# A change to a kernel

A Trainium2 kernel in Tile for eight cores. Each change is traced through the code before it is run; then its result is given, and at the end why.

## The reference

~~~python
import numpy as np
import jax
import jax.numpy as jnp
def _softmax(x, axis=-1):
    return jax.nn.softmax(x, axis=axis)
def _gelu(x):
    return jax.nn.gelu(x, approximate=True)
def _silu(x):
    return jax.nn.silu(x)
def _sigmoid(x):
    return jax.nn.sigmoid(x)
def _layernorm(x, axis=-1, eps=1e-05):
    m = jnp.mean(x, axis=axis, keepdims=True)
    v = jnp.var(x, axis=axis, keepdims=True)
    return (x - m) / jnp.sqrt(v + eps)
def _scatter_add(tgt, idx, src, axis=0):
    return tgt.at[idx].add(src)
def _segment_sum(src, seg, n):
    return jax.ops.segment_sum(src, seg, n)
kernel_name = 'mk_prb_d1_jaxref_r8_9a3f7e'
def setup_float32(seed: int=0):
    np.random.seed(seed)
    _w = jnp.asarray
    def _L0_attn_setup():
        import jax, jax.numpy as jnp
        import numpy as np
        B, S, E, H = (4, 256, 128, 16)
        D = E // H
        def _split_heads(x):
            b, s, _ = x.shape
            return x.reshape(b, s, H, D).transpose(0, 2, 1, 3)
        key = jax.random.key(0)
        ks = jax.random.split(key, 6)
        scale = 1.0 / np.sqrt(E)
        return {'inputs': jax.random.normal(ks[0], (B, S, E), dtype=jnp.float32), 'Wq': jax.random.normal(ks[1], (E, E), dtype=jnp.float32) * scale, 'bq': jnp.zeros((E,), dtype=jnp.float32), 'Wk': jax.random.normal(ks[2], (E, E), dtype=jnp.float32) * scale, 'bk': jnp.zeros((E,), dtype=jnp.float32), 'Wv': jax.random.normal(ks[3], (E, E), dtype=jnp.float32) * scale, 'bv': jnp.zeros((E,), dtype=jnp.float32), 'Wo': jax.random.normal(ks[4], (E, E), dtype=jnp.float32) * scale, 'bo': jnp.zeros((E,), dtype=jnp.float32)}
    _L0_attn_in = _L0_attn_setup()
    def _L0_ffn_setup():
        import jax, jax.numpy as jnp
        import numpy as np
        TOP_K = 2
        key = jax.random.key(0)
        k0, k1, k2, k3, k4 = jax.random.split(key, 5)
        B, S, D, H, E = (4, 256, 128, 256, 8)
        x = jax.random.normal(k0, (B, S, D), dtype=jnp.float32)
        router_w = jax.random.normal(k1, (E, D), dtype=jnp.float32) * D ** (-0.5)
        w_gate = jax.random.normal(k2, (E, D, H), dtype=jnp.float32) * D ** (-0.5)
        w_up = jax.random.normal(k3, (E, D, H), dtype=jnp.float32) * D ** (-0.5)
        w_down = jax.random.normal(k4, (E, H, D), dtype=jnp.float32) * H ** (-0.5)
        return {'x': x, 'router_w': router_w, 'w_gate': w_gate, 'w_up': w_up, 'w_down': w_down}
    _L0_ffn_in = _L0_ffn_setup()
    _d = {'L0_attn_inputs': _L0_attn_in['inputs'], 'L0_attn_Wq': _L0_attn_in['Wq'], 'L0_attn_bq': _L0_attn_in['bq'], 'L0_attn_Wk': _L0_attn_in['Wk'], 'L0_attn_bk': _L0_attn_in['bk'], 'L0_attn_Wv': _L0_attn_in['Wv'], 'L0_attn_bv': _L0_attn_in['bv'], 'L0_attn_Wo': _L0_attn_in['Wo'], 'L0_attn_bo': _L0_attn_in['bo'], 'L0_ffn_router_w': _L0_ffn_in['router_w'], 'L0_ffn_w_gate': _L0_ffn_in['w_gate'], 'L0_ffn_w_up': _L0_ffn_in['w_up'], 'L0_ffn_w_down': _L0_ffn_in['w_down']}
    _x0 = _d['L0_attn_inputs']
    _d['L0_attn_inputs'] = jax.random.normal(jax.random.fold_in(jax.random.key(0), 1), (4, 1024, 128), dtype=_x0.dtype)
    del _x0
    return _d
def reference_float32(L0_attn_inputs, L0_attn_Wq, L0_attn_bq, L0_attn_Wk, L0_attn_bk, L0_attn_Wv, L0_attn_bv, L0_attn_Wo, L0_attn_bo, L0_ffn_router_w, L0_ffn_w_gate, L0_ffn_w_up, L0_ffn_w_down):
    def _L0_attn_ref(inputs, Wq, bq, Wk, bk, Wv, bv, Wo, bo):
        import jax, jax.numpy as jnp
        import numpy as np
        B, S, E, H = (4, 256, 128, 16)
        D = E // H
        def _split_heads(x):
            b, s, _ = x.shape
            return x.reshape(b, s, H, D).transpose(0, 2, 1, 3)
        q = _split_heads(inputs @ Wq + bq)
        k = _split_heads(inputs @ Wk + bk)
        v = _split_heads(inputs @ Wv + bv)
        inv_sqrt_d = jnp.float32(1.0) / jnp.sqrt(jnp.float32(D))
        scores = jnp.einsum('bhqd,bhkd->bhqk', q, k) * inv_sqrt_d
        weights = jax.nn.softmax(scores, axis=-1)
        attn = jnp.einsum('bhqk,bhkd->bhqd', weights, v)
        attn = attn.transpose(0, 2, 1, 3).reshape(inputs.shape[0], -1, E)
        return attn @ Wo + bo
    def _L0_ffn_ref(x, router_w, w_gate, w_up, w_down):
        import jax, jax.numpy as jnp
        import numpy as np
        TOP_K = 2
        B, S, D = x.shape
        E = router_w.shape[0]
        xt = x.reshape(-1, D)
        logits = xt @ router_w.T
        topk_vals, topk_idx = jax.lax.top_k(logits, TOP_K)
        g = jax.nn.sigmoid(topk_vals)
        g = g / (g.sum(axis=-1, keepdims=True) + 1e-10)
        out = jnp.zeros_like(xt)
        for e in range(E):
            ge = jnp.sum(jnp.where(topk_idx == e, g, jnp.zeros_like(g)), axis=-1)
            h = jax.nn.silu(xt @ w_gate[e]) * (xt @ w_up[e])
            out = out + ge[:, None] * (h @ w_down[e])
        return out.reshape(B, S, D)
    x = L0_attn_inputs
    xn = _layernorm(x, axis=-1)
    x = x + _L0_attn_ref(xn, L0_attn_Wq, L0_attn_bq, L0_attn_Wk, L0_attn_bk, L0_attn_Wv, L0_attn_bv, L0_attn_Wo, L0_attn_bo) + _L0_ffn_ref(xn, L0_ffn_router_w, L0_ffn_w_gate, L0_ffn_w_up, L0_ffn_w_down)
    return x
_drawn_inputs = setup_float32
def setup_float32(seed=0):
    import zlib
    import numpy as np
    out = dict(_drawn_inputs(seed))
    spreads = {'L0_attn_bq': (0.0, 0.8),
     'L0_attn_bk': (0.0, 0.8),
     'L0_attn_bv': (0.0, 0.1),
     'L0_attn_bo': (0.0, 0.1)}
    factors = {}
    for name, (base, spread) in spreads.items():
        noise = np.random.default_rng([zlib.crc32(name.encode()), seed]).standard_normal(out[name].shape)
        drawn = base * np.exp(spread * noise) if base else spread * noise
        out[name] = jnp.asarray(drawn.astype(out[name].dtype))
    for name, factor in factors.items():
        out[name] = (out[name] * factor).astype(out[name].dtype)
    return out
def setup_inputs():
    return {k: jnp.asarray(v).astype(jnp.bfloat16) for k, v in setup_float32(0).items()}
def reference(**inputs):
    out = reference_float32(**{k: v.astype(jnp.float32) for k, v in inputs.items()})
    return jax.tree.map(lambda v: v.astype(jnp.bfloat16), out)
~~~

## The kernel

This version passes the check below. Lines that stand in the diff are not repeated here, as marked.

~~~python
import concourse.bass as bass
from concourse import mybir
from concourse.libnrt import (
    PhysicalAddress,
    get_dma_mask_from_physical,
    logical_to_physical_core_id,
)
F32 = mybir.dt.float32
BF16 = mybir.dt.bfloat16
I32 = mybir.dt.int32
ALU = mybir.AluOpType
ACT = mybir.ActivationFunctionType
AX = mybir.AxisListType
SAFE_SCORE = 70.0
def input_shard_spec():
    return {"L0_attn_inputs": (("core_a", "core_b"), None, None)}
def kernel(tc, ins, outs):
    nc = tc.nc
    out = outs[0]
    x_in = ins["L0_attn_inputs"]
    Wq, Wk, Wv, Wo = (ins["L0_attn_" + n] for n in ("Wq", "Wk", "Wv", "Wo"))
    bq, bk, bv, bo = (ins["L0_attn_" + n] for n in ("bq", "bk", "bv", "bo"))
    rw, wg, wu, wd = (ins["L0_ffn_" + n] for n in ("router_w", "w_gate", "w_up", "w_down"))
    PE, DVE, POOL, SP, ACTE = (
        mybir.EngineType.PE,
        mybir.EngineType.DVE,
        mybir.EngineType.Pool,
        mybir.EngineType.SP,
        mybir.EngineType.Activation,
    )
# ... lines 31 to 40 stand in the diff
        x_sb = cp.tile([128, 2, 4, 128], BF16, name="x_sb")
        xv = x_in[0].rearrange("(h p j) d -> h p j d", h=2, p=128, j=4)
        nc.sync.dma_start(out=x_sb[:, 0], in_=xv[0])
        nc.sync.dma_start(out=x_sb[:, 1], in_=xv[1])
# ... lines 45 to 53 stand in the diff
        nc.sync.dma_start(out=wvo[:, 0], in_=Wv[:, :])
# ... lines 55 to 77 stand in the diff
        ident = cp.tile([128, 128], BF16, name="ident")
        nc.gpsimd.memset(ident[:], 1.0)
        nc.gpsimd.affine_select(
# ... lines 81 to 95 stand in the diff
            out=blk[:], in_=blk[:], compare_op=ALU.is_ge, fill=0.0,
            base=0, pattern=[[-8, 16]], channel_multiplier=1,
        )
        nc.gpsimd.affine_select(
# ... lines 100 to 107 stand in the diff
        for i in range(8):
            nc.vector.bn_stats(out=stats[:, i], in_=x_sb[:, i // 4, i % 4])
        for i in range(8):
# ... lines 111 to 213 stand in the diff
                nc.tensor.matmul(
                    w[:, j * 128 : (j + 1) * 128], lhsT=xnT[:, h, j * 128 : (j + 1) * 128], rhs=wvo[:, 0],
                    start=True, stop=True,
                )
            nc.vector.tensor_tensor(
                out=vext[:, 4 * h : 4 * h + 4, :, 0:8],
                in0=w[:].rearrange("p (b h d) -> p b h d", h=16, d=8),
                in1=bvo_bc[:, 0].rearrange("p (h d) -> p h d", d=8).unsqueeze(1).to_broadcast([128, 4, 16, 8]),
                op=ALU.add,
            )
        xm = cp.tile([128, 4, 128], BF16, name="xm")
        mr = cp.tile([128, 2, 4], F32, name="mr")
        xmT = cp.tile([128, 4, 128], BF16, name="xmT")
        rwT = cp.tile([128, 8], BF16, name="rwT")
# ... lines 228 to 238 stand in the diff
            mvv = mv[:].rearrange("p (h j) s -> p h j s", h=2)
# ... lines 240 to 248 stand in the diff
            for j in range(4):
                nc.tensor.transpose(tr[:, j], xm[:, j], ident[:])
            nc.tensor.transpose(tr[:, 4, 0:8], rw_sb[:], ident[0:8, 0:8])
            nc.vector.tensor_copy(out=xmT[:], in_=tr[:, 0:4])
            nc.vector.tensor_copy(out=rwT[:], in_=tr[:, 4, 0:8])
        def logits():
            w = pw.tile([128, 5, 8], F32, name="w", tag="w")
            for j in range(4):
                nc.tensor.matmul(w[:, j], lhsT=xmT[:, j], rhs=rwT[:], start=True, stop=True)
            nc.tensor.matmul(w[:, 4], lhsT=ones[:, 0:128], rhs=rwT[:], start=True, stop=True)
            nc.vector.tensor_copy(out=lgc[:], in_=w[:])
            nc.gpsimd.tensor_tensor(
                out=mw[:], in0=mr[:, 0].unsqueeze(2).to_broadcast([128, 4, 8]),
                in1=lgc[:, 4].unsqueeze(1).to_broadcast([128, 4, 8]), op=ALU.mult,
            )
            nc.gpsimd.tensor_tensor(out=lg[:], in0=lgc[:, 0:4], in1=mw[:], op=ALU.subtract)
            nc.gpsimd.tensor_tensor(
                out=lg[:], in0=lg[:], in1=mr[:, 1].unsqueeze(2).to_broadcast([128, 4, 8]), op=ALU.mult
            )
        def top2():
            for j in range(4):
                nc.vector.max(out=mx8[:, j], in_=lg[:, j])
            nc.vector.memset(mx8[:, :, 2:8], 3.0e38)
            for j in range(4):
                nc.vector.match_replace(out=rep[:, j], in_to_replace=mx8[:, j], in_values=lg[:, j], imm_value=-3.0e38)
            nc.vector.tensor_tensor(out=sel[:], in0=rep[:], in1=lg[:], op=ALU.not_equal)
            nc.scalar.activation(th[:], lg[:], ACT.Tanh, scale=0.5)
            nc.gpsimd.tensor_scalar(out=th[:], in0=th[:], scalar1=1.0, scalar2=0.5, op0=ALU.add, op1=ALU.mult)
            nc.gpsimd.tensor_tensor(out=th[:], in0=th[:], in1=sel[:], op=ALU.mult)
        def gates():
            nc.vector.reduce_sum(out=gs[:], in_=th[:], axis=AX.X)
            nc.vector.tensor_scalar_add(gs[:], gs[:], 1e-10)
            nc.vector.reciprocal(gs[:], gs[:])
            nc.vector.tensor_scalar(out=gs[:], in0=gs[:], scalar1=0.5, scalar2=None, op0=ALU.mult)
# ... lines 283 to 403 stand in the diff
                    o_ps[hf] = po.tile([128, 2, 16, 9], F32, name="o_ps", tag="o")
                for b in range(2):
# ... lines 406 to 412 stand in the diff
                        )
                        fresh = False
        def norm(hf):
            o = o_ps[hf]
            rl = hpool.tile([128, 2, 16, 1], F32, name="rl")
            nc.vector.reciprocal(rl[:], o[:, :, :, 8:9])
            nc.vector.tensor_tensor(
# ... lines 420 to 438 stand in the diff
        ov = out[:].rearrange("b (h p j) d -> p (b h) (j d)", h=2, p=128, j=4)
        def gather(cc, hf):
            mine = outb[:, 2 * hf : 2 * hf + 2].rearrange("p j d -> p (j d)")
            nc.sync.dma_start(out=ov[:, 0, hf * 256 : (hf + 1) * 256], in_=mine)
            for arm in tc.SwitchCoreId([POOL], n=128):
                base = arm.logical - arm.logical % 8
                phys = [logical_to_physical_core_id(base + k, arm.node_id_4) % 128 for k in range(8)]
                masks = [get_dma_mask_from_physical(phys[k], phys[0]) for k in range(8)]
                r = arm.logical % 8
                if r == 0:
                    if hf == 0:
                        cc.wait_entry_barrier(synchronizes=[recv[:]])
                    cc.wait_inc(cc.sems[hf], sum(m.bit_count() for m in masks[1:]), acquire=[recv[:, hf]])
                else:
                    to = PhysicalAddress.from_phys(phys[0], node_id=arm.node_id_4)
                    cc.remote_dma(
                        recv[:, hf, r], mine,
# ... lines 456 to 489 stand in the diff
~~~

## The check

Each version is built for the chip and then run in the instruction-level simulator with its race detector on. The run must end, and the outputs must be finite and agree with the reference within bounds. A version can fail by a data race, a semaphore race, a deadlock, NaN or inf, wrong values, a read of memory that it has not written, or a refusal by the build. The simulator fills memory that was never written with NaN and refuses most reads of bytes that still belong to an earlier tile. Tile gives a tile its slot at its first write; tiles of one tag take their slots in the order in which the code first writes them, while other ready work may be reordered; a deadlock over slots is found when the kernel is built. The race detector takes semaphore waits and drains, with what follows from them, as order. Queue order serves between TensorE's matmuls and transposes, except in the row-tile case below; on another engine it does not order a compute instruction's write after an earlier compute instruction's read, whatever the distance. It also counts as data races, when nothing orders them, two engines on one PSUM bank and 32-partition quadrant, reads included; two matmuls from different row tiles of one tiling mode into one bank and quadrant; and two Pool instructions in which different Q7 cores both read or both write the same 16 partitions, the cores being counted from each operand's start partition. A wait on an engine's compute instruction covers its earlier compute instructions. Most reads of SBUF or PSUM bytes last written under another tensor's name are refused, padding included.

## Change 1, to the kernel above

~~~diff
--- before.py
+++ after.py
@@ -31,10 +31,10 @@
     INV = 1.0 / (8.0**0.5)
     with (
         tc.sbuf_pool(name="const", bufs=1) as cp,
-        tc.sbuf_pool(name="pp", bufs=5) as ppool,
+        tc.sbuf_pool(name="pp", bufs=6) as ppool,
         tc.sbuf_pool(name="hp", bufs=3) as hpool,
-        tc.psum_pool(name="ps", bufs=2) as ps,
-        tc.psum_pool(name="pw", bufs=2) as pw,
+        tc.psum_pool(name="ps", bufs=3) as ps,
+        tc.psum_pool(name="pw", bufs=1) as pw,
         tc.psum_pool(name="po", bufs=1) as po,
         tc.manual_schedule(engines={PE, DVE, ACTE, SP}),
     ):
@@ -45,9 +45,9 @@
         wqk = cp.tile([128, 2, 128], BF16, name="wqk")
         nc.sync.dma_start(out=wqk[:, 0], in_=Wq[:, :])
         nc.sync.dma_start(out=wqk[:, 1], in_=Wk[:, :])
-        brow = cp.tile([1, 2, 128], BF16, name="brow")
-        nc.gpsimd.dma_start(out=brow[:, 0], in_=bq[:].unsqueeze(0))
-        nc.gpsimd.dma_start(out=brow[:, 1], in_=bk[:].unsqueeze(0))
+        bqk = cp.tile([128, 2], BF16, name="bqk")
+        nc.scalar.dma_start(out=bqk[:, 0:1], in_=bq[:].unsqueeze(1))
+        nc.scalar.dma_start(out=bqk[:, 1:2], in_=bk[:].unsqueeze(1))
         wg_sb = cp.tile([128, 8, 256], BF16, name="wg_sb")
         nc.sync.dma_start(out=wg_sb[:, 0:2], in_=wg[0:2].rearrange("e d h -> d e h"))
         wvo = cp.tile([128, 2, 128], BF16, name="wvo")
@@ -55,23 +55,10 @@
         bvo_bc = cp.tile([128, 2, 128], BF16, name="bvo_bc")
         nc.sync.dma_start(out=bvo_bc[:, 0], in_=bv[:].unsqueeze(0).to_broadcast([128, 128]))
         rw_sb = cp.tile([8, 128], BF16, name="rw_sb")
-        nc.gpsimd.dma_start(out=rw_sb[:], in_=rw[:, :])
+        nc.sync.dma_start(out=rw_sb[:], in_=rw[:, :])
         nc.sync.dma_start(out=wg_sb[:, 2:8], in_=wg[2:8].rearrange("e d h -> d e h"))
-        wu_sb = cp.tile([128, 8, 256], BF16, name="wu_sb")
-        nc.sync.dma_start(out=wu_sb[:], in_=wu[:].rearrange("e d h -> d e h"))
-        wd_sb = cp.tile([128, 8, 2, 128], BF16, name="wd_sb")
-        nc.sync.dma_start(out=wd_sb[:], in_=wd[:].rearrange("e (c p) d -> p e c d", p=128))
-        nc.sync.dma_start(out=wvo[:, 1], in_=Wo[:, :])
-        nc.sync.dma_start(out=bvo_bc[:, 1], in_=bo[:].unsqueeze(0).to_broadcast([128, 128]))
         ones = cp.tile([128, 512], BF16, name="ones")
         nc.vector.memset(ones[:], 1.0)
-        wqkp = cp.tile([128, 2, 16, 32], BF16, name="wqkp")
-        nc.vector.memset(wqkp[:], 0.0)
-        vext = cp.tile([128, 8, 16, 9], BF16, name="vext")
-        nc.vector.memset(vext[:], 1.0)
-        nmT = cp.tile([128, 3, 512], BF16, name="nmT")
-        nc.vector.memset(nmT[:], 0.0)
-        mx8 = cp.tile([128, 4, 8], F32, name="mx8")
         half = nc.partition_id(engines=[DVE]) % 2
         eps = cp.tile([128, 1], F32, name="eps")
         nc.gpsimd.memset(eps[:], 1e-5)
@@ -81,15 +68,6 @@
             out=ident[:], in_=ident[:], compare_op=ALU.is_equal, fill=0.0,
             base=0, pattern=[[-1, 128]], channel_multiplier=1,
         )
-        browp = cp.tile([1, 2, 16, 32], BF16, name="browp")
-        nc.gpsimd.memset(browp[:], 0.0)
-        nc.gpsimd.memset(browp[:, 1, :, 8:9], 1.0)
-        nc.gpsimd.tensor_copy(
-            out=browp[:, :, :, 0:8], in_=brow[:].rearrange("p t (h d) -> p t h d", d=8)
-        )
-        nc.gpsimd.tensor_copy(
-            out=wqkp[:, :, :, 0:8], in_=wqk[:].rearrange("p t (h d) -> p t h d", d=8)
-        )
         blk = cp.tile([128, 16], F32, name="blk")
         nc.gpsimd.memset(blk[:], INV)
         nc.gpsimd.affine_select(
@@ -100,8 +78,15 @@
             out=blk[:], in_=blk[:], compare_op=ALU.is_ge, fill=0.0,
             base=7, pattern=[[8, 16]], channel_multiplier=-1,
         )
+        qT = cp.tile([128, 4, 512], BF16, name="qT")
+        kT = cp.tile([128, 4, 2, 512], BF16, name="kT")
+        nc.gpsimd.memset(qT[:], 0.0)
+        nc.gpsimd.memset(kT[:], 1.0)
+        vext = cp.tile([128, 8, 16, 9], BF16, name="vext")
+        scr = cp.tile([128, 2], F32, name="scr")
+        nc.scalar.activation(scr[:, 0:1], eps[:], ACT.Sqrt)
         warm = ps.tile([128, 2, 512], F32, name="warm", tag="s")
-        for i in range(14):
+        for i in range(11):
             nc.tensor.matmul(warm[:, i % 2], lhsT=ones[:, 0:128], rhs=ones[:], start=True, stop=True)
         stats = cp.tile([128, 8, 6], F32, name="stats")
         mv = cp.tile([128, 8, 2], F32, name="mv")
@@ -111,103 +96,97 @@
             nc.vector.bn_aggr(out=mv[:, i], in_=stats[:, i])
         std = cp.tile([128, 8], F32, name="std")
         nc.scalar.activation(std[:], mv[:, :, 1], ACT.Sqrt, bias=eps[:, 0:1])
+        nc.scalar.activation(scr[:, 1:2], eps[:], ACT.Tanh)
         rstd = cp.tile([128, 8], F32, name="rstd")
         nc.vector.reciprocal(rstd[:], std[:])
         nmr = cp.tile([128, 8], F32, name="nmr")
         nc.vector.scalar_tensor_tensor(
             out=nmr[:], in0=mv[:, :, 0], scalar=-1.0, in1=rstd[:], op0=ALU.mult, op1=ALU.mult
         )
+        bcol = cp.tile([128, 2], F32, name="bcol")
+        nc.gpsimd.tensor_copy(out=bcol[:], in_=bqk[:])
         xn = cp.tile([128, 2, 4, 128], BF16, name="xn")
         for i in range(8):
-            o, a = xn[:, i // 4, i % 4], x_sb[:, i // 4, i % 4]
-            if i in (2, 6):
-                nc.scalar.activation(o, a, ACT.Identity, scale=rstd[:, i : i + 1], bias=nmr[:, i : i + 1])
-            else:
-                eng = nc.gpsimd if i in (3, 7) else nc.vector
-                eng.tensor_scalar(
-                    out=o, in0=a, scalar1=rstd[:, i : i + 1], scalar2=nmr[:, i : i + 1],
-                    op0=ALU.mult, op1=ALU.add,
-                )
-        bcol_ps = pw.tile([128, 16], F32, name="bcol_ps", tag="w")
-        bp = browp[:].rearrange("p t (s g) c -> p t s (g c)", g=4)
-        for t in range(2):
-            for s in range(4):
-                c = 4 * t + s
-                nc.tensor.matmul(bcol_ps[:, c : c + 1], lhsT=bp[:, t, s], rhs=ones[0:1, 0:1], start=True, stop=True)
-            nc.tensor.matmul(bcol_ps[:, 8 + t : 9 + t], lhsT=brow[:, t], rhs=ones[0:1, 0:1], start=True, stop=True)
-        bcol = cp.tile([128, 10], F32, name="bcol")
-        tp = pw.tile([128, 8, 128], BF16, name="tp", tag="w")
-        for i in range(8):
-            nc.tensor.transpose(tp[:, i], xn[:, i // 4, i % 4], ident[:])
-        tpv = tp[:].rearrange("p (h j) t -> p h (j t)", h=2)
+            eng = nc.gpsimd if i in (2, 5, 7) else nc.vector
+            eng.tensor_scalar(
+                out=xn[:, i // 4, i % 4], in0=x_sb[:, i // 4, i % 4], scalar1=rstd[:, i : i + 1],
+                scalar2=nmr[:, i : i + 1], op0=ALU.mult, op1=ALU.add,
+            )
+        nc.gpsimd.memset(vext[:], 1.0)
+        ab = cp.tile([128, 2], F32, name="ab")
+        nc.vector.scalar_tensor_tensor(
+            out=ab[:], in0=bcol[:], scalar=-1.0, in1=bcol[:], op0=ALU.mult, op1=ALU.max
+        )
+        tp = ps.tile([128, 2, 8, 128], BF16, name="tp", tag="s")
+        for i in (0, 1, 3, 4, 2, 6, 5, 7):
+            nc.tensor.transpose(tp[:, i // 4, i % 4], xn[:, i // 4, i % 4], ident[:])
+        tpv = tp[:, :, 0:4].rearrange("p h j t -> p h (j t)")
         xnT = cp.tile([128, 2, 512], BF16, name="xnT")
         xnTm = cp.tile([128, 512], BF16, name="xnTm")
         nc.vector.tensor_copy(out=xnTm[:], in_=tpv[:, bass.ds(half, 1)].squeeze(1))
-        nc.scalar.activation(xnT[:, 1], tpv[:, 1], ACT.Copy)
-        nc.vector.tensor_copy(out=xnT[:, 0], in_=tpv[:, 0])
-        nc.vector.tensor_copy(out=bcol[:], in_=bcol_ps[:, 0:10])
-        wp = wqkp[:].rearrange("p t (s g) c -> p t s (g c)", g=4)
-        qT = cp.tile([128, 4, 512], BF16, name="qT")
-        kT = cp.tile([128, 4, 2, 512], BF16, name="kT")
+        nc.scalar.activation(xnT[:, 0], tpv[:, 0], ACT.Copy)
+        nc.vector.tensor_copy(out=xnT[:, 1], in_=tpv[:, 1])
         cq = pw.tile([128, 512], F32, name="cq", tag="w")
+        ck = ps.tile([128, 2, 512], F32, name="ck", tag="s")
         nc.tensor.matmul(cq[:], lhsT=wqk[:, 0], rhs=xnTm[:], start=True, stop=True)
-        q0 = pw.tile([128, 512], F32, name="q0", tag="w")
-        nc.tensor.matmul(q0[:], lhsT=wp[:, 0, 0], rhs=xnTm[:], start=True, stop=True)
-        ck = ps.tile([128, 2, 512], F32, name="ck", tag="s")
-        k0 = ps.tile([128, 2, 512], F32, name="k0", tag="s")
-        for h in range(2):
+        for h in (1, 0):
             nc.tensor.matmul(ck[:, h], lhsT=wqk[:, 1], rhs=xnT[:, h], start=True, stop=True)
-        for h in range(2):
-            nc.tensor.matmul(k0[:, h], lhsT=wp[:, 1, 0], rhs=xnT[:, h], start=True, stop=True)
-        nc.scalar.activation(qT[:, 0], q0[:], ACT.Identity, bias=bcol[:, 0:1])
-        nc.scalar.activation(kT[:, 0], k0[:], ACT.Identity, bias=bcol[:, 4:5])
+        qc = cp.tile([128, 512], BF16, name="qc")
+        kc = cp.tile([128, 2, 512], BF16, name="kc")
+        nc.scalar.activation(qc[:], cq[:], ACT.Identity, bias=bcol[:, 0:1])
+        nc.scalar.activation(kc[:], ck[:], ACT.Identity, bias=bcol[:, 1:2])
         am = cp.tile([128, 2], F32, name="am")
         nc.vector.tensor_reduce(out=am[:, 0:1], in_=cq[:], axis=AX.X, op=ALU.max, apply_absolute_value=True)
         nc.vector.tensor_reduce(
             out=am[:, 1:2], in_=ck[:].rearrange("p a b -> p (a b)"), axis=AX.X, op=ALU.max,
             apply_absolute_value=True,
         )
-        ab = cp.tile([128, 2], F32, name="ab")
-        nc.vector.scalar_tensor_tensor(
-            out=ab[:], in0=bcol[:, 8:10], scalar=-1.0, in1=bcol[:, 8:10], op0=ALU.mult, op1=ALU.max
-        )
+        qv = qT[:].rearrange("(g c) s q -> g c s q", g=4)
+        kv = kT[:].rearrange("(g c) s h q -> g c s (h q)", g=4)
+        for s in range(4):
+            rows = slice(32 * s, 32 * s + 32)
+            for g in range(4):
+                r0 = 32 * s + 8 * g
+                nc.sync.dma_start(out=qT[32 * g : 32 * g + 8, s], in_=qc[r0 : r0 + 8])
+                nc.sync.dma_start(out=kT[32 * g : 32 * g + 8, s], in_=kc[r0 : r0 + 8])
+        wu_sb = cp.tile([128, 8, 256], BF16, name="wu_sb")
+        nc.sync.dma_start(out=wu_sb[:], in_=wu[:].rearrange("e d h -> d e h"))
+        wd_sb = cp.tile([128, 8, 2, 128], BF16, name="wd_sb")
+        nc.sync.dma_start(out=bvo_bc[:, 1], in_=bo[:].unsqueeze(0).to_broadcast([128, 128]))
+        nc.sync.dma_start(out=wd_sb[:], in_=wd[:].rearrange("e (c p) d -> p e c d", p=128))
+        nc.sync.dma_start(out=wvo[:, 1], in_=Wo[:, :])
         nc.vector.tensor_tensor(out=am[:], in0=am[:], in1=ab[:], op=ALU.add)
         pr = cp.tile([128, 1], F32, name="pr")
         nc.vector.tensor_tensor(out=pr[:], in0=am[:, 0:1], in1=am[:, 1:2], op=ALU.mult)
         hg = cp.tile([128, 16, 512], BF16, name="hg")
-        NF = 4
-        def wg_mm(dst, c):
-            nc.tensor.matmul(
-                dst, lhsT=wg_sb[:, c // 2, (c % 2) * 128 : (c % 2 + 1) * 128], rhs=xnTm[:], start=True, stop=True
-            )
-        fill = []
-        for c0 in range(0, NF, 2):
+        def gate_mm(c0):
             gp = ps.tile([128, 2, 512], F32, name="gp", tag="s")
-            for i in range(2):
-                wg_mm(gp[:, i], c0 + i)
+            for c in (c0, c0 + 1):
+                nc.tensor.matmul(
+                    gp[:, c - c0], lhsT=wg_sb[:, c // 2, (c % 2) * 128 : (c % 2 + 1) * 128], rhs=xnTm[:],
+                    start=True, stop=True,
+                )
+            return gp
+        def gate_tanh(gp):
             tt = hpool.tile([128, 2, 512], F32, name="tt")
             nc.scalar.activation(tt[:], gp[:], ACT.Tanh, scale=0.5)
-            fill.append((c0, gp, tt))
+            return tt
+        def gate_mul(c0, gp, tt):
+            nc.vector.scalar_tensor_tensor(
+                out=hg[:, c0 : c0 + 2], in0=tt[:], scalar=1.0, in1=gp[:], op0=ALU.add, op1=ALU.mult
+            )
+        fill0 = []
+        for c0 in (0, 2):
+            gp = gate_mm(c0)
+            fill0.append((c0, gp, gate_tanh(gp)))
         bd_ps = pw.tile([1, 16], F32, name="bd_ps", tag="w")
         nc.tensor.matmul(bd_ps[:], lhsT=pr[:], rhs=blk[:], start=True, stop=True)
         bmax = cp.tile([1, 1], F32, name="bmax")
         nc.vector.reduce_max(out=bmax[:], in_=bd_ps[:], axis=AX.X)
         okf = cp.tile([1, 1], I32, name="okf")
         nc.vector.tensor_scalar(out=okf[:], in0=bmax[:], scalar1=SAFE_SCORE, scalar2=None, op0=ALU.is_le)
-        for c0, gp, tt in fill:
-            nc.vector.scalar_tensor_tensor(
-                out=hg[:, c0 : c0 + 2], in0=tt[:], scalar=1.0, in1=gp[:], op0=ALU.add, op1=ALU.mult
-            )
-        def proj(s, t, h):
-            w = pw.tile([128, 512], F32, name="w", tag="w")
-            nc.tensor.matmul(w[:], lhsT=wp[:, t, s], rhs=xnT[:, h] if t else xnTm[:], start=True, stop=True)
-            bias = bcol[:, 4 * t + s : 4 * t + s + 1]
-            if t:
-                nc.vector.tensor_scalar(out=kT[:, s, h], in0=w[:], scalar1=bias, scalar2=None, op0=ALU.add)
-            else:
-                nc.vector.scalar_tensor_tensor(
-                    out=qT[:, s], in0=w[:], scalar=bias, in1=nmT[:, s - 1], op0=ALU.add, op1=ALU.add
-                )
+        for f in fill0:
+            gate_mul(*f)
         def vproj(h):
             w = pw.tile([128, 512], F32, name="w", tag="w")
             for j in range(4):
@@ -228,11 +207,16 @@
         lgc = cp.tile([128, 5, 8], F32, name="lgc")
         lg = cp.tile([128, 4, 8], F32, name="lg")
         mw = cp.tile([128, 4, 8], F32, name="mw")
+        mx8 = cp.tile([128, 4, 8], F32, name="mx8")
         rep = cp.tile([128, 4, 8], F32, name="rep")
         sel = cp.tile([128, 4, 8], F32, name="sel")
         th = cp.tile([128, 4, 8], F32, name="th")
         gs = cp.tile([128, 4], F32, name="gs")
         gate = cp.tile([128, 4, 8], BF16, name="gate")
+        gT = cp.tile([8, 512], BF16, name="gT")
+        gD = nc.dram_tensor("gD", [8, 512], BF16)
+        gB = cp.tile([128, 8, 512], BF16, name="gB")
+        xge = cp.tile([128, 8, 512], BF16, name="xge")
         xbo = cp.tile([128, 4, 128], F32, name="xbo")
         def own():
             nc.vector.tensor_copy(out=xm[:], in_=x_sb[:, bass.ds(half, 1)].squeeze(1))
@@ -240,9 +224,6 @@
             nc.vector.tensor_copy(out=mr[:, 0], in_=mvv[:, bass.ds(half, 1), :, 0].squeeze(1))
             nc.vector.tensor_copy(
                 out=mr[:, 1], in_=rstd[:].rearrange("p (h j) -> p h j", h=2)[:, bass.ds(half, 1)].squeeze(1)
-            )
-            nc.gpsimd.tensor_tensor(
-                out=xbo[:], in0=xm[:], in1=bvo_bc[:, 1].unsqueeze(1).to_broadcast([128, 4, 128]), op=ALU.add
             )
         def xtr():
             tr = pw.tile([128, 5, 128], BF16, name="tr", tag="w")
@@ -283,121 +264,94 @@
             nc.vector.tensor_tensor(
                 out=gate[:], in0=th[:], in1=gs[:].unsqueeze(2).to_broadcast([128, 4, 8]), op=ALU.mult
             )
-        xge = cp.tile([128, 8, 512], BF16, name="xge")
+        def gate_bc():
+            w = pw.tile([8, 512], F32, name="w", tag="w")
+            for j in range(4):
+                nc.tensor.matmul(
+                    w[:, j * 128 : (j + 1) * 128], lhsT=gate[:, j], rhs=ident[:], start=True, stop=True
+                )
+            nc.vector.tensor_copy(out=gT[:], in_=w[:])
+            nc.sync.dma_start(out=gD[:], in_=gT[:])
+            for e in range(0, 8, 4):
+                nc.sync.dma_start(
+                    out=gB[:, e : e + 4], in_=gD[e : e + 4].unsqueeze(0).to_broadcast([128, 4, 512])
+                )
+            nc.gpsimd.tensor_tensor(
+                out=xbo[:], in0=xm[:], in1=bvo_bc[:, 1].unsqueeze(1).to_broadcast([128, 4, 128]), op=ALU.add
+            )
         def scale_x(e):
-            w = pw.tile([128, 512], F32, name="w", tag="w")
-            for j in range(4):
-                nc.tensor.matmul(
-                    w[:, j * 128 : (j + 1) * 128], lhsT=gate[:, j, e : e + 1].to_broadcast([128, 128]),
-                    rhs=ident[:], start=True, stop=True,
-                )
-            nc.vector.tensor_tensor(out=xge[:, e], in0=w[:], in1=xnTm[:], op=ALU.mult)
-        def gact(c):
-            w = pw.tile([128, 512], F32, name="w", tag="w")
-            wg_mm(w[:], c)
-            t1 = hpool.tile([128, 512], F32, name="t1")
-            nc.scalar.activation(t1[:], w[:], ACT.Tanh, scale=0.5)
-            nc.vector.scalar_tensor_tensor(
-                out=hg[:, c], in0=t1[:], scalar=1.0, in1=w[:], op0=ALU.add, op1=ALU.mult
-            )
-        acc = po.tile([128, 4, 128], F32, name="acc", tag="acc")
-        hts = {}
+            nc.vector.tensor_tensor(out=xge[:, e], in0=gB[:, e], in1=xnTm[:], op=ALU.mult)
+        hT = cp.tile([128, 16, 512], BF16, name="hT")
         def up(c):
             w = pw.tile([128, 512], F32, name="w", tag="w")
             nc.tensor.matmul(
                 w[:], lhsT=wu_sb[:, c // 2, (c % 2) * 128 : (c % 2 + 1) * 128], rhs=xge[:, c // 2],
                 start=True, stop=True,
             )
-            hts[c] = hpool.tile([128, 512], BF16, name="hT")
-            nc.vector.tensor_tensor(out=hts[c][:], in0=hg[:, c], in1=w[:], op=ALU.mult)
-        def down(c):
-            for j in range(4):
+            nc.vector.tensor_tensor(out=hT[:, c], in0=hg[:, c], in1=w[:], op=ALU.mult)
+        res = cp.tile([128, 4, 128], F32, name="res")
+        accs = {}
+        def down(hf, c):
+            if c == 0:
+                accs[hf] = pw.tile([128, 2, 128], F32, name="acc", tag="w")
+            for j in range(2):
+                q0 = (2 * hf + j) * 128
                 nc.tensor.matmul(
-                    acc[:, j], lhsT=hts[c][:, j * 128 : (j + 1) * 128], rhs=wd_sb[:, c // 2, c % 2],
-                    start=(c == 0 and j == 0), stop=False, skip_group_check=True,
-                )
-        side = []
-        for s in (1, 2, 3):
-            side += [(proj, s, 0, 0), (proj, s, 1, 0), (proj, s, 1, 1)]
-            if s == 1:
-                side += [(own,), (xtr,), (logits,)]
-            if s == 2:
-                side += [(gact, 4), (top2,), (gact, 5), (gates,)]
-        prev = None
-        for e in range(8):
-            side.append((scale_x, e))
-            for c in (2 * e, 2 * e + 1):
-                if c >= 6:
-                    side.append((gact, c))
-            for c in (2 * e, 2 * e + 1):
-                side.append((up, c))
-                if prev is not None:
-                    side.append((down, prev))
-                prev = c
-        side.append((down, prev))
+                    accs[hf][:, j], lhsT=hT[:, c, q0 : q0 + 128], rhs=wd_sb[:, c // 2, c % 2],
+                    start=(c == 0 and j == 0), stop=(c == 15 and j == 1), skip_group_check=True,
+                )
+            if c == 15:
+                nc.vector.tensor_tensor(
+                    out=res[:, 2 * hf : 2 * hf + 2], in0=accs[hf][:], in1=xbo[:, 2 * hf : 2 * hf + 2], op=ALU.add
+                )
         ok = nc.values_load(okf[0:1, 0:1], engines=[PE, DVE], min_val=0, max_val=1)
         with tc.If(ok == 0, preferred_fallthrough_block=False):
-            for s in range(4):
-                if s == 0:
-                    qs, ks = qT[:, 0], kT[:, 0]
-                else:
-                    qf = hpool.tile([128, 512], BF16, name="qf")
-                    kf = hpool.tile([128, 2, 512], BF16, name="kf")
-                    qs, ks = qf[:], kf[:]
-                    for t, h in ((0, 0), (1, 0), (1, 1)):
-                        w = pw.tile([128, 512], F32, name="w", tag="w")
-                        nc.tensor.matmul(
-                            w[:], lhsT=wp[:, t, s], rhs=xnT[:, h] if t else xnTm[:], start=True, stop=True
-                        )
-                        nc.vector.tensor_scalar(
-                            out=ks[:, h] if t else qs, in0=w[:],
-                            scalar1=bcol[:, 4 * t + s : 4 * t + s + 1], scalar2=None, op0=ALU.add,
-                        )
+            for j in range(4):
                 nm = hpool.tile([128, 4, 4, 32], BF16, name="nm")
                 nc.vector.memset(nm[:], 0.0)
-                for j in range(4):
-                    for g in range(4):
-                        m2 = hpool.tile([128, 2], F32, name="m2")
-                        for kk in range(2):
-                            sc = pw.tile([128, 512], F32, name="sc", tag="w")
-                            nc.tensor.matmul(
-                                sc[:],
-                                lhsT=qs[32 * g : 32 * g + 32, j * 128 : (j + 1) * 128],
-                                rhs=ks[32 * g : 32 * g + 32, kk],
-                                start=True, stop=True,
-                            )
-                            nc.vector.tensor_reduce(out=m2[:, kk : kk + 1], in_=sc[:], axis=AX.X, op=ALU.max)
-                        nc.vector.tensor_reduce(
-                            out=nm[:, j, g, 8:9], in_=m2[:], axis=AX.X, op=ALU.max, negate=True,
+                for h in range(16):
+                    s, g = divmod(h, 4)
+                    m2 = hpool.tile([128, 2], F32, name="m2")
+                    for kk in range(2):
+                        sc = pw.tile([128, 512], F32, name="sc", tag="w")
+                        nc.tensor.matmul(
+                            sc[:],
+                            lhsT=qT[32 * g : 32 * g + 32, s, j * 128 : (j + 1) * 128],
+                            rhs=kT[32 * g : 32 * g + 32, s, kk],
+                            start=True, stop=True,
                         )
+                        nc.vector.tensor_reduce(out=m2[:, kk : kk + 1], in_=sc[:], axis=AX.X, op=ALU.max)
+                    nc.vector.tensor_reduce(
+                        out=nm[:, s, g, 8:9], in_=m2[:], axis=AX.X, op=ALU.max, negate=True,
+                    )
                 nt = pw.tile([128, 4, 128], BF16, name="nt", tag="w")
-                for j in range(4):
-                    nc.tensor.transpose(nt[:, j], nm[:, j].rearrange("p g c -> p (g c)"), ident[:])
-                ntv = nt[:].rearrange("p j q -> p (j q)")
-                if s == 0:
-                    nc.vector.tensor_tensor(out=qT[:, 0], in0=qT[:, 0], in1=ntv, op=ALU.add)
-                else:
-                    nc.vector.tensor_copy(out=nmT[:, s - 1], in_=ntv)
-        units = [(hf, s, kbp, g) for hf in range(2) for s in range(4) for kbp in range(4) for g in range(4)]
-        groups = [units[i : i + 2] for i in range(0, len(units), 2)]
-        NG = len(groups)
+                for s in range(4):
+                    nc.tensor.transpose(nt[:, s], nm[:, s].rearrange("p g c -> p (g c)"), ident[:])
+                nc.vector.tensor_tensor(
+                    out=qT[:, :, j * 128 : (j + 1) * 128], in0=qT[:, :, j * 128 : (j + 1) * 128],
+                    in1=nt[:], op=ALU.add,
+                )
+        quads = [(hf, s, kbp) for hf in range(2) for s in range(4) for kbp in range(4)]
+        NQ = len(quads)
         o_ps = [None, None]
         outb = cp.tile([128, 4, 128], BF16, name="outb")
         at = cp.tile([128, 4, 16, 8], BF16, name="at")
-        def scores(grp):
-            st = ps.tile([128, 2, 512], F32, name="st", tag="s")
+        def scores(k):
+            hf, s, kbp = quads[k]
+            st = [ps.tile([128, 2, 512], F32, name="st", tag="s") for _ in range(2)]
             for b in range(2):
-                for i, (hf, s, kbp, g) in enumerate(grp):
-                    kb = 2 * kbp + b
+                kb = 2 * kbp + b
+                for g in range(4):
                     nc.tensor.matmul(
-                        st[:, i, b * 256 : (b + 1) * 256],
+                        st[g // 2][:, g % 2, b * 256 : (b + 1) * 256],
                         lhsT=kT[32 * g : 32 * g + 32, s, kb // 4, (kb % 4) * 128 : (kb % 4 + 1) * 128],
                         rhs=qT[32 * g : 32 * g + 32, s, hf * 256 : (hf + 1) * 256],
                         start=True, stop=True,
                     )
             return st
-        def pvmul(grp, pt):
-            for i, (hf, s, kbp, g) in enumerate(grp):
+        def pvmul(k, pts):
+            hf, s, kbp = quads[k]
+            for g in range(4):
                 h = 4 * s + g
                 fresh = o_ps[hf] is None
                 if fresh:
@@ -406,7 +360,7 @@
                     for j in range(2):
                         nc.tensor.matmul(
                             o_ps[hf][:, j, h],
-                            lhsT=pt[:, i, b * 256 + j * 128 : b * 256 + (j + 1) * 128],
+                            lhsT=pts[g // 2][:, g % 2, b * 256 + j * 128 : b * 256 + (j + 1) * 128],
                             rhs=vext[:, 2 * kbp + b, h],
                             start=fresh, stop=(kbp == 3 and h == 15 and b == 1 and j == 1),
                             skip_group_check=True,
@@ -420,19 +374,18 @@
                 out=at[:, 2 * hf : 2 * hf + 2], in0=o[:, :, :, 0:8], in1=rl[:].to_broadcast([128, 2, 16, 8]),
                 op=ALU.mult,
             )
-        def finish(hf):
+        atT = cp.tile([128, 4, 128], BF16, name="atT")
+        def attr(hf):
             atp = pw.tile([128, 2, 128], BF16, name="atp", tag="w")
             for j in range(2):
                 nc.tensor.transpose(atp[:, j], at[:, 2 * hf + j].rearrange("p h d -> p (h d)"), ident[:])
-            atT = hpool.tile([128, 2, 128], BF16, name="atT")
-            nc.vector.tensor_copy(out=atT[:], in_=atp[:])
+            nc.vector.tensor_copy(out=atT[:, 2 * hf : 2 * hf + 2], in_=atp[:])
+        def finish(hf):
+            w = pw.tile([128, 2, 128], F32, name="w", tag="w")
             for j in range(2):
-                nc.tensor.matmul(
-                    acc[:, 2 * hf + j], lhsT=atT[:, j], rhs=wvo[:, 1], start=False, stop=True, skip_group_check=True
-                )
+                nc.tensor.matmul(w[:, j], lhsT=atT[:, 2 * hf + j], rhs=wvo[:, 1], start=True, stop=True)
             nc.vector.tensor_tensor(
-                out=outb[:, 2 * hf : 2 * hf + 2], in0=acc[:, 2 * hf : 2 * hf + 2],
-                in1=xbo[:, 2 * hf : 2 * hf + 2], op=ALU.add,
+                out=outb[:, 2 * hf : 2 * hf + 2], in0=w[:], in1=res[:, 2 * hf : 2 * hf + 2], op=ALU.add,
             )
         recv = cp.tile([128, 2, 8, 256], BF16, name="recv")
         nc.gpsimd.memset(recv[:], 0.0)
@@ -456,34 +409,57 @@
                         remote_sem=cc.sems[hf], pid=to.pnc, routing_id=to.rid, dma_engine_mask=masks[r],
                     )
             nc.sync.dma_start(out=ov[:, 1:8, hf * 256 : (hf + 1) * 256], in_=recv[:, hf, 1:8])
+        NG = 6
+        early = {0: [(vproj, 0)], 1: [(xtr,)], 2: [(top2,)], 3: [(gate_bc,)]}
+        late = {0: [(vproj, 1), (own,)], 1: [(logits,)], 2: [(gates,)]}
+        side = []
+        for e in range(8):
+            side += [(scale_x, e), (up, 2 * e), (up, 2 * e + 1)]
+        side.append((attr, 0))
+        for hf in range(2):
+            side += [(down, hf, c) for c in range(16)]
+            if hf == 0:
+                side += [(finish, 0), "send"]
+        sent = False
+        cost = {up: 427, down: 220, attr: 250, finish: 250}
         with tc.collective(replica_groups=[list(range(8))], shared_outs=[recv[:]], sems=2) as cc:
-            sts = [scores(groups[0]), scores(groups[1])]
-            vproj(0)
-            vproj(1)
-            credit = 0.0
-            pend = None
-            sent = False
-            for gi, grp in enumerate(groups):
-                pt = ppool.tile([128, 2, 512], BF16, name="pt")
-                nc.scalar.activation(pt[:], sts[gi][:], ACT.Exp, scale=INV)
-                if gi + 2 < NG:
-                    sts.append(scores(groups[gi + 2]))
-                if pend is not None:
-                    pvmul(*pend)
-                pend = (grp, pt)
-                if gi == NG // 2:
-                    norm(0)
-                credit += 1.25
-                while credit >= 1 and side:
-                    f, *args = side.pop(0)
-                    f(*args)
-                    if f is not down and f is not own:
-                        credit -= 1
-                if not side and not sent and gi > NG // 2:
-                    finish(0)
-                    gather(cc, 0)
-                    sent = True
-            pvmul(*pend)
+            def run(items, budget):
+                while items and budget > 0:
+                    it = items.pop(0)
+                    if it == "send":
+                        gather(cc, 0)
+                        continue
+                    it[0](*it[1:])
+                    budget -= cost.get(it[0], 0)
+            nxt = scores(0)
+            prev = None
+            for k in range(NQ):
+                sts, pts = nxt, []
+                for st in sts:
+                    pt = ppool.tile([128, 2, 512], BF16, name="pt")
+                    nc.scalar.activation(pt[:], st[:], ACT.Exp, scale=INV)
+                    pts.append(pt)
+                if prev is not None:
+                    pvmul(*prev)
+                    if k == NQ // 2:
+                        norm(0)
+                prev = (k, pts)
+                if k < NG:
+                    gp = gate_mm(4 + 2 * k)
+                    gate_mul(4 + 2 * k, gp, gate_tanh(gp))
+                for f, *a in early.get(k, []):
+                    f(*a)
+                if k >= 5:
+                    run(side, 300)
+                if k + 1 < NQ:
+                    nxt = scores(k + 1)
+                for f, *a in late.get(k, []):
+                    f(*a)
+                if k >= 5:
+                    run(side, 300)
+            run(side, 1e9)
+            pvmul(*prev)
             norm(1)
+            attr(1)
             finish(1)
             gather(cc, 1)
~~~

### Trace

1. Hunks in order.
- Pools: `pp` 5→6, `ps` 2→3, `pw` 2→1; `po` keeps one buffer.
- Loads: `brow` becomes `bqk` [128,2] on the ACT queue; `rw_sb` moves to SP; the `wu`, `wd`, `Wo`, `bo` loads move later on SP; `wqkp`, `browp`, `nmT` go.
- Setup: `qT` is filled with 0 and `kT` with 1 by gpsimd; there is a new `scr`, and 11 warm matmuls.
- Projection: `tp` [128,2,8,128] BF16 takes tag "s"; compact `qc`, `kc` are spread to `qT`, `kT` by 32 SP DMAs.
- Gates: `gT` goes to DRAM `gD` and is broadcast to `gB`.
- FFN: `hT` is whole; `accs[hf]` sits in tag "w" and `res` in SBUF.
- Attention: quads replace pairs; `attr` is split out of `finish`.
- Schedule: `early`, `late`, and a cost-driven `run(side, 300)`.

2. PSUM space. Tag "s" tiles are 2×512×4 = 4096 B, two banks; three buffers take six banks. Tag "w" takes one and tag "o" (2·16·9·4 = 1152 B) one. That is 8 of the 8 banks. `tp` is 2·8·128·2 = 4096 B, so half h sits in bank h. It fits.

3. Do the spread rows match the heads? `r0 = 32 * s + 8 * g` = 8(4s+g), the start of head 4s+g, and goes to partitions 32g..32g+8 of slice s. Rows 8..31 of a group are 0 in `qT` and 1 in `kT`, contributing zero. In the `If`, `nm[:, s, g, 8:9]` transposes to row 32g+8, where `kT` is 1, so the negative maximum is added once per score. All heads of one j are reduced before that j's columns are changed. The DMAs follow the memsets on overlapping bytes, which Tile tracks. `qv`, `kv` and `rows` are unused.

4. Are the new operands legal? gpsimd touches only SBUF here: `bqk`, `bcol`, `xn`, `xbo`. Each VectorE instruction on PSUM has one PSUM tensor input: `gate_mul` reads `gp`, `up` reads `w`, `down` reads `accs[hf]`. `scr` reads `eps`, set by `nc.gpsimd.memset(eps[:], 1e-5)`. `ab` reads `bcol`, written just above by the copy. Nothing objectionable.

5. Can tag "w", with one buffer, lock up? Order: `cq`, `bd_ps`, the `If`'s `sc` and `nt`, `vproj(0)`, `vproj(1)`, `tr`, logits `w`, gate `w`, the `up` tiles, `atp`, `acc`. `accs[0]` is held from `down(0, 0)` to `down(0, 15)`; in `side` only downs lie between, and the loop's other users of "w" end at k = 3. `finish(0)` follows the `res` read. `accs[1]` closes before `attr(1)`. No cycle appears.

6. Tag "s", three buffers. At trip k two `st` tiles and, for k < 6, one `gp` are live. `scores(k + 1)` needs at most the two slots that the exps release; those exps precede `gate_tanh` on ACT and need nothing later on PE. First trip: c0 = 4; sixth: c0 = 14, which completes `hg`. Tag "o": `norm(0)` comes at k = 16 after `pvmul` of quad 15; quad 16 opens `o_ps[1]` at k = 17. That order is sound.

7. Accumulation in `accs[hf]`. `start=(c == 0 and j == 0)` clears the bits of the whole bank; j = 1 then overwrites where bits are clear, as the Trainium skill's PSUM page describes for two groups sharing a bank. The columns are disjoint, so both sums hold.

8. Is `gD` ordered? The write `gD[:]` from `gT` and two reads follow on SP. The Trainium skill's DMA page says that two DMAs on one queue are not ordered unless the issuer waits for completion. Tile records dependencies by access, but whether a plain `nc.dram_tensor` is covered is not shown. This stays open as a possible race.

9. Early and late order. k=0: `vproj(0)`, then `vproj(1)`, `own`; k=1: `xtr` reads `xm`, then `logits`; k=2: `top2`, then `gates`; k=3: `gate_bc`. `scale_x` starts at k = 5, after `gB` is issued. Every reader here follows its writer in the code.

10. Does `side` respect its producers? `attr(0)` reads `at[:, 0:2]`, whose only writer is `norm(0)`, called under `if k == NQ // 2:`. NQ = 2·4·4 = 32, so that is k = 16. Nothing in `run` holds `attr` back, so its trip has to be counted.
- `run(side, 300)` is called twice per trip from k = 5.
- Call 1 (k = 5): `scale_x(0)` costs 0 through `cost.get(it[0], 0)`; `up(0)` costs 427, leaving −127; stop.
- Call 2: `up(1)`, stop. Call 3 (k = 6): `scale_x(1)`, `up(2)`, stop.
- Every call therefore consumes exactly one `up`. Sixteen ups take sixteen calls, k = 5 to 12.
- Call 17, the first at k = 13: `attr(0)` is popped, 300 − 250 = 50 remains, then `down(0, 0)`.

11. So `attr(0)` is traced at k = 13 and `norm(0)` at k = 16. Could anything have filled `at` earlier? `at = cp.tile([128, 4, 128]...` style creation, here `[128, 4, 16, 8]`, has no memset, and the printed lines show only `norm` writing it. At k = 13, `pvmul` has reached quad 12, so the head sums are not even complete. PE keeps code order under `manual_schedule`, and Tile would see the later `norm(0)` as a write after the read, which fixes the wrong order. The transposes `nc.tensor.transpose(atp[:, j], at[:, 2 * hf + j]...` thus read bytes never written, on every schedule. The old loop called `norm(0)` at the half and `finish(0)` only when `gi > NG // 2`; that guard was removed.

12. Later places: `finish(0)` would use the bad `atT` and send it by `gather`; `attr(1)` follows `norm(1)` and is sound.

13. Weighing. The `gD` ordering is only possible and rests on unseen tracking. The read of `at` three trips before its first write is certain, independent of timing. The forecast is a refused read of unwritten memory, with NaN as the form it would otherwise take.

Verdict before the run: it reads memory that it has not written, or goes out of bounds (chance of passing: 3 in 100).

### Result

The version produced NaN or inf.

~~~text
concourse.bass_interp.WorkerFailure: Worker process crashed during simulation: 1 (exit code 1), 2 (exit code 1), 3 (exit code 1), 4 (exit code 1), 5 (exit code 1), 6 (exit code 1), 7 (exit code 1), 8 (exit code 1)
Worker 1 raised bass_rust.NonfiniteError: atp_1431 has 32768 nan elements, 100%
(The other workers' errors are in this exception's `raised`, and on stderr.)
~~~

## Trying a fix

Steps 10 and 11 found it: worker 1's `atp_1431`, 128·2·128 = 32768 elements and all NaN, is the tile of `attr(0)`, run at k = 13. A repair must place it after `norm(0)`; behind the sixteen `down(0, c)` no one holds "w".

~~~diff
--- before.py
+++ after.py
@@ -416,9 +416,8 @@
         for e in range(8):
             side += [(scale_x, e), (up, 2 * e), (up, 2 * e + 1)]
-        side.append((attr, 0))
         for hf in range(2):
             side += [(down, hf, c) for c in range(16)]
             if hf == 0:
-                side += [(finish, 0), "send"]
+                side += [(attr, 0), (finish, 0), "send"]
         sent = False
         cost = {up: 427, down: 220, attr: 250, finish: 250}
~~~

Calls 17 to 24 of `run`, at k = 13 to 16, each take two downs (300 − 220 = 80, then −140). Call 25, at k = 17, takes `attr(0)`, after `norm(0)` at k = 16. `accs[0]` has closed by then, so "w" cannot lock up, and no PSUM is added. The margin is one call. What remains is the `gD` order of step 8, or a race the crash hid. Chance of passing: 84 in 100.

The patched version passed the check.

The run confirms that tracing `attr(0)` after `norm(0)` removes the NaN; the patched version was not run on a chip. It cures the fault and gives up only the transposes' place ahead of the downs. "The margin is one call" is false: `norm(0)` precedes both `run` calls of k = 16, so calls 23 and 24 would do too. Nothing ties `side` to `norm(0)`; a test of k in `run` would.

## Why change 1 failed

Tile takes dependencies from code order, so a read traced before the only write of its bytes waits for nothing; the NaN fill is the check's. Before the change the transposes stood inside `finish`, behind the test on `gi`.

On a chip, not run, it is harm: the code transposes `at` before its values exist, and `finish(0)` and `gather(cc, 0)` send the result, so half the output is built from leftover bytes.

The trace in hindsight. Steps 10 and 11 decided it, and their counts of calls and trips hold.

Step 13 is false in "a refused read of unwritten memory": the read went ahead, and the error is NaN in the transposes' output. Step 11 misquotes "`at = cp.tile([128, 4, 128]...`"; the line is `at = cp.tile([128, 4, 16, 8], BF16, name="at")`.

Step 8's possible second fault, `gD`, rested on unseen tracking. The patched version keeps those lines and passed, so the check finds no race there; that settles nothing about a chip.

To carry over. When a helper split out of a guarded call is put on a cost-driven work list, count the trip at which the list reaches it and compare it with the trip that calls the writer of its input; within one trip, compare their places in the code.
